# A change to a kernel

A Trainium2 kernel in Tile for eight cores. Each change is traced through the code before it is run; then its result is given, and at the end why.

## The inputs

From the reference program:

~~~python
kernel_name = 'mk_metaformer_d1_conv_nchw1024_568e23'
~~~

The reference program's inputs, by name, type and shape, before any split over the cores:

~~~text
x: bfloat16 [16, 1024, 12, 16]
L0_conv_cheb: bfloat16 [3, 1024, 1024]
L0_conv_W1: bfloat16 [12]
L0_conv_W2: bfloat16 [16, 12]
L0_conv_W3: bfloat16 [16]
L0_conv_bs: bfloat16 [1, 1024, 1024]
L0_conv_Vs: bfloat16 [1024, 1024]
L0_conv_U1: bfloat16 [1024]
L0_conv_U2: bfloat16 [16, 1024]
L0_conv_U3: bfloat16 [16]
L0_conv_be: bfloat16 [1, 12, 12]
L0_conv_Ve: bfloat16 [12, 12]
L0_conv_Theta: bfloat16 [3, 16, 16]
L0_ffn_W_base: bfloat16 [1024, 1024]
L0_ffn_b_base: bfloat16 [1024]
L0_ffn_gate_W: bfloat16 [10, 1024]
L0_ffn_gate_b: bfloat16 [10]
L0_ffn_lora_down: bfloat16 [10, 4, 1024]
L0_ffn_lora_up: bfloat16 [10, 1024, 4]
~~~

## The kernel

This version passes the check below. Lines that stand in the diff are not repeated here, as marked.

~~~python
from concourse import mybir
import concourse.bass as bass
from concourse.libnrt import PhysicalAddress
from concourse.masks import make_identity
from concourse.replica_groups import get_dma_mask_from_physical, logical_to_physical_core_id
ACT = mybir.ActivationFunctionType
OP = mybir.AluOpType
AX = mybir.AxisListType
ET = mybir.EngineType
BF = mybir.dt.bfloat16
F32 = mybir.dt.float32
PSUM = bass.MemoryType.PSUM
def input_shard_spec():
    return {"x": (("core_a", "core_b", "hbm"), None, None, None)}
def peer(arm, r):
    return logical_to_physical_core_id(arm.logical - arm.logical % 8 + r, arm.node_id_4)
def kernel(tc, ins, outs):
    nc = tc.nc
    x = ins["x"]
    full = lambda h: h[(slice(None),) * len(h.shape)]
    g = lambda n: full(ins["L0_conv_" + n])
    f = lambda n: full(ins["L0_ffn_" + n])
    out = outs[0]
    outv = out.rearrange("(r b) (p t) h w -> b p r (t h w)", b=2, t=8)
# ... lines 25 to 30 stand in the diff
        sm = es.enter_context(tc.tile_pool(name="sm", bufs=2))
        big = es.enter_context(tc.tile_pool(name="big", bufs=3, space=PSUM))
        acc = es.enter_context(tc.tile_pool(name="acc", bufs=2, space=PSUM))
# ... lines 34 to 39 stand in the diff
        gbr = cst.tile([1, 10], BF, name="gbr")
        bet = cst.tile([12, 12], BF, name="bet")
        ver = cst.tile([12, 12], BF, name="ver")
        bb = cst.tile([128, 8], BF, name="bb")
        sig = [reg.tile([128, 8, 1024], BF, name="sig%d" % b, offset=16384 * b) for b in range(2)]
        lupraw = reg.tile([106, 4096], BF, name="lupraw", offset=16384)
        glraw = reg.tile([50, 1024], BF, name="glraw", offset=24576)
        ust = reg.tile([17, 1024], BF, name="ust", offset=26624)
# ... lines 48 to 55 stand in the diff
        nc.gpsimd.dma_start(out=fst[:, 0:1], in_=g("U3").unsqueeze(1))
        nc.gpsimd.dma_start(out=fst[:, 1:2], in_=g("W3").unsqueeze(1))
        nc.sync.dma_start(out=w1r[:], in_=g("W1").unsqueeze(0))
# ... lines 59 to 176 stand in the diff
            nc.vector.tensor_reduce(em[:], ep[0:12, 0:12], axis=AX.X, op=OP.max, negate=True)
# ... lines 178 to 305 stand in the diff
            nc.vector.tensor_tensor(va[:], mb[:, 0:192], mb[:, 0:192], op=OP.mult)
# ... lines 307 to 329 stand in the diff
                nc.vector.tensor_scalar(n1[0:n], t8[0:n, 0:1], -1.0, None, op0=OP.mult)
                ex = sm.tile([128, 10], F32, name="ex")
                nc.scalar.activation(ex[0:n], lg[0:n], ACT.Exp, bias=n1[0:n], scale=1.0)
                mk = sm.tile([128, 10], F32, name="mk")
                nc.vector.tensor_scalar(mk[0:n], lg[0:n], t8[0:n, 1:2], None, op0=OP.is_ge)
                wu = sm.tile([128, 10], F32, name="wu")
                nc.vector.tensor_tensor(wu[0:n], ex[0:n], mk[0:n], op=OP.mult)
                ws = sm.tile([128, 1], F32, name="ws")
# ... lines 338 to 367 stand in the diff
                        dst = peer(arm, 0)
                        pa = PhysicalAddress.from_phys(dst, node_id=arm.node_id_4)
                        cc.remote_dma(land[:, arm.logical % 8 - 1], obf, remote_sem=cc.sems[0], pid=pa.pnc, routing_id=pa.rid, dma_engine_mask=get_dma_mask_from_physical(arm.pa.phys, dst))
                    else:
                        cc.wait_entry_barrier(synchronizes=[land[:]])
# ... lines 373 to 431 stand in the diff
~~~

## The check

Each version is built for the chip and then run in the instruction-level simulator with its race detector on. The run must end, and the outputs must be finite and agree with the reference within bounds. A version can fail by a data race, a semaphore race, a deadlock, NaN or inf, wrong values, a read of memory that it has not written, or a refusal by the build. The simulator fills memory that was never written with NaN and refuses most reads of bytes that still belong to an earlier tile. Tile gives a tile its slot at its first write; tiles of one tag take their slots in the order in which the code first writes them, while other ready work may be reordered; a deadlock over slots is found when the kernel is built.

## Change 1, to the kernel above

~~~diff
--- before.py
+++ after.py
@@ -25,6 +25,7 @@
     import contextlib
     es = contextlib.ExitStack()
     with es:
+        es.enter_context(tc.manual_schedule(engines={ET.PE, ET.DVE, ET.Activation, ET.Pool, ET.SP}))
         cst = es.enter_context(tc.tile_pool(name="cst", bufs=1))
         reg = es.enter_context(tc.tile_pool(name="reg", bufs=1))
         wk = es.enter_context(tc.tile_pool(name="wk", bufs=2))
@@ -34,6 +35,19 @@
         bigt = lambda: big.tile([128, 1024], F32, tag="big", name="bigt")
         trt = lambda: acc.tile([128, 1024], BF, tag="acc", name="trt")
         acct = lambda: acc.tile([128, 512], F32, tag="acc", name="acct")
+        idb = cst.tile([128, 128], BF, name="idb")
+        make_identity(nc, idb[:])
+        ones = cst.tile([128, 128], BF, name="ones")
+        nc.vector.memset(ones[:], 1.0)
+        nhalf = cst.tile([128, 1], F32, name="nhalf")
+        nc.vector.memset(nhalf[:], -0.5)
+        onesn = cst.tile([128, 128], BF, name="onesn")
+        nc.vector.memset(onesn[:], 1.0 / 1024.0)
+        dum = cst.tile([1, 2], F32, name="dum")
+        nc.vector.memset(dum[:], 0.0)
+        tsel = cst.tile([96, 2, 12], F32, name="tsel")
+        nc.vector.memset(tsel[:], 0.0)
+        nc.scalar.activation(dum[:, 1:2], dum[:, 0:1], ACT.Exp)
         xs = cst.tile([128, 2, 8, 192], BF, name="xs")
         fst = cst.tile([16, 62], BF, name="fst")
         w1r = cst.tile([1, 12], BF, name="w1r")
@@ -48,8 +62,8 @@
         vt = reg.tile([128, 8, 1024], BF, name="vt", offset=32768)
         cheb = cst.tile([128, 3, 8, 1024], BF, name="cheb")
         bst = cst.tile([128, 8, 1024], BF, name="bst", tag="bsw")
+        nc.scalar.dma_start(out=ust[1:17], in_=g("U2"))
         nc.sync.dma_start(out=xs[:, 0], in_=x[0].rearrange("(t p) a c -> p t (a c)", p=128))
-        nc.scalar.dma_start(out=ust[1:17], in_=g("U2"))
         nc.scalar.dma_start(out=ust[0:1], in_=g("U1").unsqueeze(0))
         nc.sync.dma_start(out=fst[:, 2:14], in_=g("W2"))
         nc.scalar.dma_start(out=fst[:, 14:62].rearrange("f (k o) -> f k o", k=3), in_=g("Theta").rearrange("k f o -> f k o"))
@@ -59,118 +73,137 @@
         nc.scalar.dma_start(out=bet[:], in_=g("be")[0])
         nc.sync.dma_start(out=ver[:], in_=g("Ve"))
         bsr = g("bs")[0].rearrange("(t p) m -> p t m", p=128)
-        for h in range(2):
+        def load_bs(h):
             nc.sync.dma_start(out=bst[:, :, 512 * h : 512 * h + 512], in_=bsr[:, :, 512 * h : 512 * h + 512])
+        load_bs(0)
         Vs = g("Vs")
         for t in range(8):
             nc.sync.dma_start_transpose(out=vt[:, t], in_=Vs[:, 128 * t : 128 * t + 128])
+        load_bs(1)
         chr_ = g("cheb").rearrange("k (t p) m -> p k t m", p=128)
         def load_cheb(q):
             for k in range(3):
                 nc.sync.dma_start(out=cheb[:, k, :, q * 256 : (q + 1) * 256], in_=chr_[:, k, :, q * 256 : (q + 1) * 256])
         load_cheb(0)
-        nc.sync.dma_start(out=xs[:, 1], in_=x[1].rearrange("(t p) a c -> p t (a c)", p=128))
-        for q in range(1, 4):
-            load_cheb(q)
         nc.gpsimd.dma_start(out=gbr[:], in_=f("gate_b").unsqueeze(0))
         nc.gpsimd.dma_start(out=bb[:], in_=f("b_base").rearrange("(p t) -> p t", t=8))
         nc.gpsimd.dma_start(out=glraw[0:10], in_=f("gate_W"))
         nc.gpsimd.dma_start(out=glraw[10:50], in_=f("lora_down").rearrange("e r d -> (e r) d"))
         for r in range(4):
             nc.gpsimd.dma_start(out=lupraw[32 * r : 32 * r + 10], in_=f("lora_up").rearrange("e o r -> e (o r)"))
-        idb = cst.tile([128, 128], BF, name="idb")
-        make_identity(nc, idb[:])
+        nc.sync.dma_start(out=xs[:, 1], in_=x[1].rearrange("(t p) a c -> p t (a c)", p=128))
+        for q in range(1, 4):
+            load_cheb(q)
+        xT = [cst.tile([97, 1024], BF, name="xT%d" % c) for c in range(2)]
+        nc.gpsimd.memset(xT[0][96:97], 1.0)
+        nc.gpsimd.memset(xT[1][96:97], 1.0)
+        pf = [cst.tile([96, 2, 3, 32], F32, name="pf%d" % c) for c in range(2)]
+        hw = [cst.tile([128, 4, 32], BF, name="hw%d" % c) for c in range(2)]
+        for c in range(2):
+            nc.gpsimd.memset(pf[c][:], 0.0)
+            nc.gpsimd.memset(hw[c][:], 0.0)
+        lupT = cst.tile([128, 1024], BF, name="lupT")
+        nc.gpsimd.memset(lupT[:], 0.0)
         idf = cst.tile([128, 128], F32, name="idf")
         nc.vector.tensor_copy(idf[:], idb[:])
-        ones = cst.tile([128, 128], BF, name="ones")
-        nc.vector.memset(ones[:], 1.0)
-        nhalf = cst.tile([128, 1], F32, name="nhalf")
-        nc.vector.memset(nhalf[:], -0.5)
-        onesn = cst.tile([128, 128], BF, name="onesn")
-        nc.vector.memset(onesn[:], 1.0 / 1024.0)
         a16 = cst.tile([128, 8], F32, name="a16")
         nc.vector.tensor_reduce(a16[:], idf[:].rearrange("p (a b) -> p a b", b=16), axis=AX.X, op=OP.add)
         fm = cst.tile([128, 16], F32, name="fm")
         nc.vector.tensor_reduce(fm[:], idf[:].rearrange("p (a b) -> p b a", b=16), axis=AX.X, op=OP.add)
-        tsel = cst.tile([96, 2, 12], F32, name="tsel")
-        nc.vector.memset(tsel[:], 0.0)
         for c in range(2):
             nc.vector.tensor_copy(tsel[:, c, 6 * c : 6 * c + 6], a16[0:96, 0:6])
         fmT = cst.tile([16, 6, 16], BF, name="fmT")
         nc.vector.tensor_copy(fmT[:], idb[0:16, 0:16].unsqueeze(1).to_broadcast([16, 6, 16]))
-        pst = acct()
-        nc.tensor.matmul(pst[0:96, 0:62], lhsT=fmT[:].rearrange("p a b -> p (a b)"), rhs=fst[:], start=True, stop=True)
-        nc.tensor.matmul(pst[0:128, 64:76], lhsT=ones[0:1, :], rhs=w1r[:], start=True, stop=True)
+        ut = cst.tile([128, 8, 17], BF, name="ut")
+        su = cst.tile([96, 17], F32, name="su")
         frep = cst.tile([96, 62], F32, name="frep")
-        nc.vector.tensor_copy(frep[:], pst[0:96, 0:62])
         w1b = cst.tile([96, 12], F32, name="w1b")
-        nc.vector.tensor_copy(w1b[:], pst[0:96, 64:76])
         u3s = cst.tile([96, 2, 12], F32, name="u3s")
-        nc.vector.tensor_scalar(u3s[:], tsel[:], frep[:, 0:1], None, op0=OP.mult)
-        vet_p = trt()
-        nc.tensor.transpose(vet_p[0:12, 0:12], ver[:], idb[0:12, 0:12])
         vet = cst.tile([12, 12], F32, name="vet")
-        nc.vector.tensor_copy(vet[:], vet_p[0:12, 0:12])
-        up = trt()
-        for t in range(8):
-            nc.tensor.transpose(up[:, t * 32 : t * 32 + 17], ust[:, 128 * t : 128 * t + 128], idb[0:17, 0:17])
-        ut = cst.tile([128, 8, 17], BF, name="ut")
-        nc.vector.tensor_copy(ut[:], up[:].rearrange("p (t c) -> p t c", c=32)[:, 0:8, 0:17])
-        sup = acct()
-        for t in range(8):
-            nc.tensor.matmul(sup[:, 0:17], lhsT=ones[:], rhs=ut[:, t], start=t == 0, stop=t == 7)
-        su = cst.tile([96, 17], F32, name="su")
-        nc.vector.tensor_copy(su[:], sup[0:96, 0:17])
-        lhsA = cst.tile([76, 1024], BF, name="lhsA")
-        rhsA = cst.tile([76, 1024], BF, name="rhsA")
-        nc.gpsimd.memset(lhsA[:], 0.0)
-        nc.gpsimd.memset(rhsA[:], 0.0)
+        def consts_a():
+            up = trt()
+            for t in range(8):
+                nc.tensor.transpose(up[:, t * 32 : t * 32 + 17], ust[:, 128 * t : 128 * t + 128], idb[0:17, 0:17])
+            nc.vector.tensor_copy(ut[:], up[:].rearrange("p (t c) -> p t c", c=32)[:, 0:8, 0:17])
+        def consts_b():
+            pst = acct()
+            nc.tensor.matmul(pst[0:96, 0:62], lhsT=fmT[:].rearrange("p a b -> p (a b)"), rhs=fst[:], start=True, stop=True)
+            nc.tensor.matmul(pst[0:128, 64:76], lhsT=ones[0:1, :], rhs=w1r[:], start=True, stop=True)
+            nc.vector.tensor_copy(frep[:], pst[0:96, 0:62])
+            nc.vector.tensor_copy(w1b[:], pst[0:96, 64:76])
+            nc.vector.tensor_scalar(u3s[:], tsel[:], frep[:, 0:1], None, op0=OP.mult)
+            vet_p = trt()
+            nc.tensor.transpose(vet_p[0:12, 0:12], ver[:], idb[0:12, 0:12])
+            nc.vector.tensor_copy(vet[:], vet_p[0:12, 0:12])
+            sup = acct()
+            for t in range(8):
+                nc.tensor.matmul(sup[:, 0:17], lhsT=ones[:], rhs=ut[:, t], start=t == 0, stop=t == 7)
+            nc.vector.tensor_copy(su[:], sup[0:96, 0:17])
+        lhsA = cst.tile([96, 1024], BF, name="lhsA")
+        rhsA = cst.tile([96, 1024], BF, name="rhsA")
+        Cs = [cst.tile([97, 576], BF, name="C%d" % c) for c in range(2)]
+        Y = [None, None]
         def front(b):
-            xT, mv, rs, nm = [], [], [], []
+            rs, nm = [], []
+            mv = sm.tile([96, 2, 2], F32, name="mv")
             for c in range(2):
                 xp = trt()
                 for t in range(8):
                     nc.tensor.transpose(xp[0:96, t * 128 : (t + 1) * 128], xs[:, b, t, 96 * c : 96 * c + 96], idb[:])
-                xc = cst.tile([97, 1024], BF, name="xT%d" % c, tag="xT%d" % c)
-                nc.scalar.copy(xc[0:96], xp[0:96])
-                nc.gpsimd.memset(xc[96:97], 1.0)
+                    if t == 3:
+                        yield
+                nc.scalar.copy(xT[c][0:96], xp[0:96])
                 st = sm.tile([96, 2, 6], F32, name="st")
                 nc.vector.bn_stats(st[:, 0], xp[0:96, 0:512])
                 nc.vector.bn_stats(st[:, 1], xp[0:96, 512:1024])
-                m = sm.tile([96, 2], F32, name="mv")
-                nc.vector.bn_aggr(m[:], st[:].rearrange("p a b -> p (a b)"))
-                r = sm.tile([96, 1], F32, name="rs")
-                nc.vector.tensor_scalar(r[:], m[:, 1:2], 1e-6, None, op0=OP.add)
-                nc.gpsimd.tensor_tensor(r[:], r[:], nhalf[0:96], op=OP.pow)
-                n = sm.tile([96, 1], F32, name="nm")
-                nc.vector.tensor_scalar(n[:], m[:, 0:1], -1.0, None, op0=OP.mult)
-                xT.append(xc), rs.append(r), nm.append(n)
+                nc.vector.bn_aggr(mv[:, c], st[:].rearrange("p a b -> p (a b)"))
+                yield
+            r2 = sm.tile([96, 2], F32, name="r2")
+            nc.vector.tensor_scalar(r2[:], mv[:, :, 1], 1e-6, None, op0=OP.add)
+            nc.gpsimd.tensor_tensor(r2[:], r2[:], nhalf[0:96].to_broadcast([96, 2]), op=OP.pow)
+            n2 = sm.tile([96, 2], F32, name="n2")
+            nc.vector.tensor_scalar(n2[:], mv[:, :, 0], -1.0, None, op0=OP.mult)
+            rs = [r2[:, c : c + 1] for c in range(2)]
+            nm = [n2[:, c : c + 1] for c in range(2)]
+            nb = sm.tile([96, 2], BF, name="nb")
+            nc.vector.tensor_copy(nb[:], n2[:])
+            if b == 0:
+                consts_b()
             gp = acct()
             for c in range(2):
                 for t in range(8):
                     nc.tensor.matmul(gp[0:96, 32 * c : 32 * c + 17], lhsT=xs[:, b, t, 96 * c : 96 * c + 96], rhs=ut[:, t], start=t == 0, stop=t == 7)
-            gl, da = [], []
-            for c in range(2):
-                gt = sm.tile([96, 17], F32, name="gt")
-                nc.vector.scalar_tensor_tensor(gt[:], su[:], nm[c][:], gp[0:96, 32 * c : 32 * c + 17], op0=OP.mult, op1=OP.add)
-                nc.vector.tensor_scalar(gt[:], gt[:], rs[c][:], None, op0=OP.mult)
+            yield
+            gt = sm.tile([96, 2, 17], F32, name="gt")
+            da = []
+            for c in range(2):
+                nc.vector.scalar_tensor_tensor(gt[:, c], su[:], nm[c], gp[0:96, 32 * c : 32 * c + 17], op0=OP.mult, op1=OP.add)
+            for c in range(2):
+                nc.vector.tensor_scalar(gt[:, c], gt[:, c], rs[c], None, op0=OP.mult)
                 d = sm.tile([96, 16], F32, name="da")
-                nc.vector.tensor_scalar(d[:], fm[0:96], gt[:, 0:1], None, op0=OP.mult)
-                gl.append(gt), da.append(d)
+                nc.vector.tensor_scalar(d[:], fm[0:96], gt[:, c, 0:1], None, op0=OP.mult)
+                da.append(d)
+            yield
+            yield
             hp = acct()
             for c in range(2):
                 nc.tensor.matmul(hp[0:16, 0:12], lhsT=da[c][:], rhs=tsel[:, c], start=c == 0, stop=c == 1)
             for c in range(2):
-                nc.tensor.matmul(hp[0:16, 16:28], lhsT=gl[c][:, 1:17], rhs=u3s[:, c], start=c == 0, stop=c == 1)
+                nc.tensor.matmul(hp[0:16, 16:28], lhsT=gt[:, c, 1:17], rhs=u3s[:, c], start=c == 0, stop=c == 1)
             ah = sm.tile([16, 28], F32, name="ah")
             nc.vector.tensor_copy(ah[:, 0:12], hp[0:16, 0:12])
             nc.vector.tensor_copy(ah[:, 16:28], hp[0:16, 16:28])
+            yield
+            yield
             pp = acct()
             nc.tensor.matmul(pp[0:12, 0:12], lhsT=ah[:, 0:12], rhs=ah[:, 16:28], start=True, stop=True)
             sg = sm.tile([12, 12], F32, name="sg")
             nc.vector.tensor_tensor(sg[:], pp[0:12, 0:12], bet[:], op=OP.add)
             nc.scalar.activation(sg[:], sg[:], ACT.Tanh, scale=0.5)
             nc.vector.tensor_scalar(sg[:], sg[:], 0.5, 0.5, op0=OP.mult, op1=OP.add)
+            yield
+            yield
+            yield
             ep = acct()
             nc.tensor.matmul(ep[0:12, 0:12], lhsT=sg[:], rhs=vet[:], start=True, stop=True)
             em = sm.tile([12, 1], F32, name="em")
@@ -178,128 +211,188 @@
             ee = sm.tile([12, 12], F32, name="ee")
             esum = sm.tile([12, 1], F32, name="esum")
             nc.scalar.activation(ee[:], ep[0:12, 0:12], ACT.Exp, bias=em[:], scale=1.0, accum_out=esum[:])
+            if b == 0:
+                nc.scalar.activation(dum[:, 1:2], dum[:, 0:1], ACT.Sigmoid)
             nc.vector.reciprocal(esum[:], esum[:])
             eb = sm.tile([12, 12, 16], F32, name="eb")
             nc.vector.tensor_scalar(eb[:], ee[:].unsqueeze(2).to_broadcast([12, 12, 16]), esum[:], None, op0=OP.mult)
+            yield
+            yield
+            yield
             rp = acct()
-            er, PLf, PLh, PLl = [], [], [], []
             for c in range(2):
                 nc.tensor.matmul(rp[0:96, 16 * c : 16 * c + 12], lhsT=eb[:, 6 * c : 6 * c + 6].rearrange("p a b -> p (a b)"), rhs=idf[0:12, 0:12], start=True, stop=True)
-            for c in range(2):
-                e = sm.tile([96, 12], F32, name="er")
-                nc.vector.tensor_scalar(e[:], rp[0:96, 16 * c : 16 * c + 12], rs[c][:], None, op0=OP.mult)
-                ew = sm.tile([96, 12], F32, name="ew")
-                ewr = sm.tile([96, 1], F32, name="ewr")
-                nc.vector.tensor_tensor(ew[:], e[:], w1b[:], op=OP.mult)
-                nc.vector.tensor_reduce(ewr[:], ew[:], axis=AX.X, op=OP.add)
-                pf = sm.tile([96, 4, 32], F32, name="pf")
-                nc.gpsimd.memset(pf[:], 0.0)
-                nc.vector.tensor_scalar(pf[:, 0:2, 0:12], frep[:, 2:14].unsqueeze(1).to_broadcast([96, 2, 12]), ewr[:], None, op0=OP.mult)
-                nc.vector.tensor_scalar(pf[:, 2:4, 0:12], e[:].unsqueeze(1).to_broadcast([96, 2, 12]), frep[:, 1:2], None, op0=OP.mult)
-                ph = sm.tile([96, 128], BF, name="ph")
-                pf2 = pf[:].rearrange("p a b -> p (a b)")
-                nc.vector.tensor_copy(ph[:], pf2)
-                pl = sm.tile([96, 128], BF, name="pl")
-                nc.vector.tensor_tensor(pl[:], pf2, ph[:], op=OP.subtract)
-                er.append(e), PLf.append(pf2), PLh.append(ph), PLl.append(pl)
-            bp = acct()
-            for c in range(2):
-                nc.tensor.matmul(bp[:, 0:1], lhsT=PLf[c], rhs=nm[c][:], start=c == 0, stop=c == 1)
-            bl = sm.tile([128, 1], F32, name="bl")
-            nc.vector.tensor_copy(bl[:], bp[:, 0:1])
-            lp = bigt()
-            for h in range(2):
-                hs = slice(h * 512, (h + 1) * 512)
-                i = 0
-                for c in range(2):
-                    for P in (PLh, PLl):
-                        nc.tensor.matmul(lp[:, hs], lhsT=P[c][:], rhs=xT[c][0:96, hs], start=i == 0, stop=i == 3)
-                        i += 1
-            nc.scalar.activation(lhsA[0:44], lp[0:44], ACT.Identity, bias=bl[0:44], scale=1.0)
-            rtmp = wk.tile([128, 1024], BF, name="rtmp", tag="eT")
-            nc.scalar.activation(rhsA[0:44], lp[64:108], ACT.Identity, bias=bl[64:108], scale=1.0)
-            nc.scalar.activation(rtmp[64:76], lp[64:76], ACT.Identity, bias=bl[64:76], scale=1.0)
-            nc.vector.tensor_copy(lhsA[64:76], lhsA[0:12])
-            nc.vector.scalar_tensor_tensor(lhsA[32:44], lp[32:44], bl[32:44], lhsA[32:44], op0=OP.add, op1=OP.subtract)
-            nc.vector.scalar_tensor_tensor(rhsA[64:76], lp[64:76], bl[64:76], rtmp[64:76], op0=OP.add, op1=OP.subtract)
-            return xT, er, nm
-        def makeC(xT, er, nm):
-            C = []
-            for c in range(2):
-                cc = cst.tile([97, 576], BF, name="C%d" % c, tag="C%d" % c)
+            er = sm.tile([96, 2, 12], F32, name="er")
+            ew = sm.tile([96, 2, 12], F32, name="ew")
+            ewr = sm.tile([96, 2], F32, name="ewr")
+            for c in range(2):
+                nc.vector.tensor_scalar(er[:, c], rp[0:96, 16 * c : 16 * c + 12], rs[c], None, op0=OP.mult)
+            nc.vector.tensor_tensor(ew[:], er[:], w1b[:].unsqueeze(1).to_broadcast([96, 2, 12]), op=OP.mult)
+            nc.vector.tensor_reduce(ewr[:], ew[:], axis=AX.X, op=OP.add)
+            ph, pl = [], []
+            for c in range(2):
+                nc.vector.tensor_scalar(pf[c][:, 0, :, 0:12], frep[:, 2:14].unsqueeze(1).to_broadcast([96, 3, 12]), ewr[:, c : c + 1], None, op0=OP.mult)
+                nc.vector.tensor_scalar(pf[c][:, 1, :, 0:12], er[:, c].unsqueeze(1).to_broadcast([96, 3, 12]), frep[:, 1:2], None, op0=OP.mult)
+                h_ = sm.tile([96, 2, 96], BF, name="ph")
+                l_ = sm.tile([96, 2, 96], BF, name="pl")
+                pfv = pf[c][:].rearrange("p a r k -> p a (r k)")
+                nc.vector.tensor_copy(h_[:], pfv)
+                nc.vector.tensor_tensor(l_[:], pfv, h_[:], op=OP.subtract)
+                ph.append(h_), pl.append(l_)
+            for c in range(2):
                 for k in range(3):
                     nc.gpsimd.tensor_tensor(
-                        cc[0:96, 192 * k : 192 * (k + 1)].rearrange("p (u o) -> p u o", o=16),
-                        er[c][:].unsqueeze(2).to_broadcast([96, 12, 16]),
+                        Cs[c][0:96, 192 * k : 192 * (k + 1)].rearrange("p (u o) -> p u o", o=16),
+                        er[:, c].unsqueeze(2).to_broadcast([96, 12, 16]),
                         frep[:, 14 + 16 * k : 30 + 16 * k].unsqueeze(1).to_broadcast([96, 12, 16]),
                         op=OP.mult,
                     )
-                C.append(cc)
-            nb = sm.tile([96, 2], BF, name="nb")
-            for c in range(2):
-                nc.vector.tensor_copy(nb[:, c : c + 1], nm[c][:])
+            for _ in range(6 * b):
+                yield
+            bp = acct()
+            for a in range(2):
+                for c in range(2):
+                    nc.tensor.matmul(bp[0:96, a : a + 1], lhsT=pf[c][:, a].rearrange("p r k -> p (r k)"), rhs=nm[c], start=c == 0, stop=c == 1)
+            bl = sm.tile([96, 2], F32, name="bl")
+            nc.vector.tensor_copy(bl[:], bp[0:96, 0:2])
+            for h in range(2):
+                hs = slice(h * 512, (h + 1) * 512)
+                lp = bigt()
+                for a in range(2):
+                    for c in range(2):
+                        for P in (ph, pl):
+                            nc.tensor.matmul(lp[0:96, 512 * a : 512 * a + 512], lhsT=P[c][:, a], rhs=xT[c][0:96, hs], start=(c == 0 and P is ph), stop=(c == 1 and P is pl))
+                            yield
+                L, R = lp[:, 0:512], lp[:, 512:1024]
+                nc.scalar.activation(lhsA[:, hs], L[0:96], ACT.Identity, bias=bl[:, 0:1], scale=1.0)
+                nc.scalar.activation(rhsA[:, hs], R[0:96], ACT.Identity, bias=bl[:, 1:2], scale=1.0)
+                nc.vector.scalar_tensor_tensor(lhsA[32:44, hs], L[32:44], bl[32:44, 0:1], lhsA[32:44, hs], op0=OP.add, op1=OP.subtract)
+                nc.vector.scalar_tensor_tensor(rhsA[64:76, hs], R[64:76], bl[64:76, 1:2], rhsA[64:76, hs], op0=OP.add, op1=OP.subtract)
+                if b == 0:
+                    yield
             for h in range(2):
                 bp2 = acct()
                 for c in range(2):
-                    nc.tensor.matmul(bp2[96:97, 0:288], lhsT=nb[:, c : c + 1], rhs=C[c][0:96, 288 * h : 288 * h + 288], start=c == 0, stop=c == 1, tile_position=(0, 96))
-                nc.vector.tensor_copy(C[1][96:97, 288 * h : 288 * h + 288], bp2[96:97, 0:288])
-            return C
-        def yproj(xT, C):
-            y = cst.tile([128, 8, 3, 192], BF, name="ysb", tag="ysb")
+                    nc.tensor.matmul(bp2[96:97, 0:288], lhsT=nb[:, c : c + 1], rhs=Cs[c][0:96, 288 * h : 288 * h + 288], start=c == 0, stop=c == 1, tile_position=(0, 96))
+                yield
+                nc.vector.tensor_copy(Cs[1][96:97, 288 * h : 288 * h + 288], bp2[96:97, 0:288])
+        def yproj(b):
+            y = Y[b] = cst.tile([128, 8, 3, 192], BF, name="ysb%d" % b, tag="ysb")
             for t in range(8):
-                yp = bigt()
+                yv = y[:, t].rearrange("p k a -> p (k a)")
                 for h in range(2):
+                    yp = acct()
                     ns = slice(288 * h, 288 * h + 288)
                     ts = slice(128 * t, 128 * t + 128)
-                    nc.tensor.matmul(yp[:, 512 * h : 512 * h + 288], lhsT=xT[0][0:96, ts], rhs=C[0][0:96, ns], start=True, stop=False)
-                    nc.tensor.matmul(yp[:, 512 * h : 512 * h + 288], lhsT=xT[1][0:97, ts], rhs=C[1][0:97, ns], start=False, stop=True)
-                nc.scalar.copy(y[:, t].rearrange("p k a -> p (k a)").rearrange("p (h n) -> p h n", h=2), yp[:].rearrange("p (h n) -> p h n", h=2)[:, :, 0:288])
-            return y
+                    nc.tensor.matmul(yp[:, 0:288], lhsT=xT[0][0:96, ts], rhs=Cs[0][0:96, ns], start=True, stop=False)
+                    nc.tensor.matmul(yp[:, 0:288], lhsT=xT[1][0:97, ts], rhs=Cs[1][0:97, ns], start=False, stop=True)
+                    nc.scalar.copy(yv[:, ns], yp[:, 0:288])
+                    if b == 0 or h:
+                        yield
+        def prods0():
+            for t in range(0, 8, 2):
+                zp = bigt()
+                for u in range(2):
+                    us = slice(512 * u, 512 * u + 512)
+                    nc.tensor.matmul(zp[:, us], lhsT=idb[:], rhs=bst[:, t + u, 0:512], start=True, stop=False)
+                    nc.tensor.matmul(zp[:, us], lhsT=lhsA[0:76, 128 * (t + u) : 128 * (t + u) + 128], rhs=rhsA[0:76, 0:512], start=False, stop=True)
+                nc.scalar.activation(sig[0][:, t : t + 2, 0:512], zp[:].rearrange("p (u n) -> p u n", u=2), ACT.Sigmoid)
+                yield
         def prods(b, h):
             hs = slice(h * 512, (h + 1) * 512)
             for t in range(0, 8, 2):
                 zp = bigt()
                 for u in range(2):
-                    nc.tensor.matmul(zp[:, 512 * u : 512 * u + 512], lhsT=lhsA[:, 128 * (t + u) : 128 * (t + u) + 128], rhs=rhsA[:, hs], start=True, stop=True)
-                nc.vector.tensor_tensor(sig[b][:, t : t + 2, hs], zp[:].rearrange("p (u n) -> p u n", u=2), bst[:, t : t + 2, hs], op=OP.add)
-            for t in range(0, 8, 4):
-                nc.scalar.activation(sig[b][:, t : t + 4, hs], sig[b][:, t : t + 4, hs], ACT.Sigmoid)
-        def stile(b, s):
+                    nc.tensor.matmul(zp[:, 512 * u : 512 * u + 512], lhsT=lhsA[0:76, 128 * (t + u) : 128 * (t + u) + 128], rhs=rhsA[0:76, hs], start=True, stop=True)
+                    yield
+                sv = sig[b][:, t : t + 2, hs]
+                nc.vector.tensor_tensor(sv, zp[:].rearrange("p (u n) -> p u n", u=2), bst[:, t : t + 2, hs], op=OP.add)
+                if b == 0:
+                    nc.scalar.activation(sv, sv, ACT.Sigmoid)
+                    if t == 6:
+                        nc.scalar.activation(dum[:, 1:2], dum[:, 0:1], ACT.Exp)
+                else:
+                    yield
+        def sigs(b, h):
+            sv = sig[b][:, :, 512 * h : 512 * h + 512]
+            nc.scalar.activation(sv[:, 0:4], sv[:, 0:4], ACT.Sigmoid)
+            nc.scalar.activation(sv[:, 4:8], sv[:, 4:8], ACT.Sigmoid)
+            nc.scalar.activation(dum[:, 1:2], dum[:, 0:1], ACT.Exp)
+            yield
+        ED, MR = {}, {}
+        def S(i):
+            b, s = divmod(i, 8)
             sp = bigt()
             vs = slice(128 * s, 128 * s + 128)
             for t in range(8):
                 for h in range(2):
                     hs = slice(h * 512, (h + 1) * 512)
                     nc.tensor.matmul(sp[:, hs], lhsT=sig[b][:, t, vs], rhs=vt[:, t, hs], start=t == 0, stop=t == 7)
+                yield
             nmx = sm.tile([128, 1], F32, name="nmx")
             nc.vector.tensor_reduce(nmx[:], sp[:], axis=AX.X, op=OP.max, negate=True)
             eT = wk.tile([128, 1024], BF, name="eT")
-            den = sm.tile([128, 1], F32, name="den", bufs=3)
+            den = sm.tile([128, 1], F32, name="den", bufs=4)
             nc.scalar.activation(eT[:], sp[:], ACT.Exp, bias=nmx[:], scale=1.0, accum_out=den[:])
+            E = wk.tile([128, 8, 128], BF, name="E")
+            nc.sync.dma_start_transpose(out=E[:], in_=eT[:])
+            ED[i] = E, den
+        def Mk(i):
+            E, den = ED.pop(i)
+            s = i % 8
+            M = wk.tile([128, 3, 8, 128], BF, name="M", bufs=3)
+            vs = slice(128 * s, 128 * s + 128)
+            nc.gpsimd.tensor_tensor(M[:, 2], E[:], cheb[:, 2, :, vs], op=OP.mult)
             rd = sm.tile([128, 1], F32, name="rd", bufs=4)
             nc.vector.reciprocal(rd[:], den[:])
-            E = wk.tile([128, 8, 128], BF, name="E")
-            nc.sync.dma_start_transpose(out=E[:], in_=eT[:])
-            M = wk.tile([128, 3, 8, 128], BF, name="M", bufs=3)
-            for k in range(3):
+            for k in range(2):
                 nc.vector.tensor_tensor(M[:, k], E[:], cheb[:, k, :, vs], op=OP.mult)
-            return M, rd
-        def ctile(b, s, M, rd, y, xx, x1A):
+            MR[i] = M, rd
+        xx = [wk.tile([128, 8, 2, 192], BF, name="xx%d" % b, bufs=1) for b in range(2)]
+        x1A = [wk.tile([128, 8, 192], BF, name="x1A%d" % b, bufs=1) for b in range(2)]
+        def conv(i):
+            b, s = divmod(i, 8)
+            M, rd = MR.pop(i)
             cp = acct()
-            i = 0
+            n = 0
             for k in range(3):
                 for t in range(8):
-                    nc.tensor.matmul(cp[:, 0:192], lhsT=M[:, k, t], rhs=y[:, t, k], start=i == 0, stop=i == 23)
-                    i += 1
+                    nc.tensor.matmul(cp[:, 0:192], lhsT=M[:, k, t], rhs=Y[b][:, t, k], start=n == 0, stop=n == 23)
+                    n += 1
+                    if n % 5 == 0:
+                        yield
             cr = sm.tile([128, 192], F32, name="cr")
             nc.scalar.activation(cr[:], cp[:, 0:192], ACT.Relu, scale=rd[:])
-            nc.vector.tensor_tensor(xx[:, s, 0], cr[:], xs[:, b, s], op=OP.add)
-            nc.scalar.activation(xx[:, s, 1], xx[:, s, 0], ACT.Square)
-            nc.sync.dma_start(out=x1A[16 * s : 16 * s + 16], in_=xx[:, s, 0])
-        def ffn_a(xx):
+            nc.vector.tensor_tensor(xx[b][:, s, 0], cr[:], xs[:, b, s], op=OP.add)
+            nc.scalar.activation(xx[b][:, s, 1], xx[b][:, s, 0], ACT.Square)
+            nc.sync.dma_start(out=x1A[b][16 * s : 16 * s + 16], in_=xx[b][:, s, 0])
+        glt = cst.tile([128, 8, 50], BF, name="glt")
+        gbb = cst.tile([128, 10], F32, name="gbb")
+        bbf = cst.tile([128, 8], F32, name="bbf")
+        def gates():
+            glp = trt()
+            for s in range(8):
+                nc.tensor.transpose(glp[:, s * 64 : s * 64 + 50], glraw[:, 128 * s : 128 * s + 128], idb[0:50, 0:50])
+            gbp = acct()
+            nc.tensor.matmul(gbp[:, 0:10], lhsT=ones[0:1, :], rhs=gbr[:], start=True, stop=True)
+            yield
+            nc.vector.tensor_copy(glt[:], glp[:].rearrange("p (s c) -> p s c", c=64)[:, 0:8, 0:50])
+            nc.vector.tensor_copy(gbb[:], gbp[:, 0:10])
+            nc.vector.tensor_copy(bbf[:], bb[:])
+            for r in range(4):
+                nc.gpsimd.tensor_copy(lupT[32 * r : 32 * r + 10], lupraw[32 * r : 32 * r + 10].rearrange("e (o r) -> e o r", r=4)[:, :, r])
+                yield
+        wt = cst.tile([128, 8, 1024], BF, name="wt", tag="bsw")
+        def wload():
+            for t in range(8):
+                nc.sync.dma_start_transpose(out=wt[:, t], in_=f("W_base")[:, 128 * t : 128 * t + 128])
+            yield
+        def ffn(b):
             mq = acct()
             for s in range(8):
-                nc.tensor.matmul(mq[:, 0:384], lhsT=onesn[:], rhs=xx[:, s].rearrange("p a b -> p (a b)"), start=s == 0, stop=s == 7)
+                nc.tensor.matmul(mq[:, 0:384], lhsT=onesn[:], rhs=xx[b][:, s].rearrange("p a b -> p (a b)"), start=s == 0, stop=s == 7)
+                if s % 3 == 2:
+                    yield
             mb = sm.tile([128, 384], F32, name="mb", bufs=1)
             nc.vector.tensor_copy(mb[:], mq[:, 0:384])
             va = sm.tile([128, 192], F32, name="va", bufs=1)
@@ -307,23 +400,29 @@
             nc.vector.tensor_tensor(va[:], mb[:, 192:384], va[:], op=OP.subtract)
             nc.vector.tensor_scalar(va[:], va[:], 0.0, 1e-5, op0=OP.max, op1=OP.add)
             nc.scalar.activation(va[:], va[:], ACT.Sqrt)
-            nc.vector.reciprocal(va[:], va[:])
+            nc.scalar.activation(dum[:, 1:2], dum[:, 0:1], ACT.Exp)
             mbb = sm.tile([128, 2, 192], BF, name="mbb", bufs=1)
             nc.vector.tensor_copy(mbb[:, 0], mb[:, 0:192])
+            xn = wk.tile([128, 8, 192], BF, name="xn", bufs=1)
+            nc.vector.tensor_tensor(xn[:], xx[b][:, :, 0], mbb[:, 0].unsqueeze(1).to_broadcast([128, 8, 192]), op=OP.subtract)
+            for _ in range(6):
+                yield
+            nc.vector.reciprocal(va[:], va[:])
             nc.vector.tensor_copy(mbb[:, 1], va[:])
-            xn = wk.tile([128, 8, 192], BF, name="xn", bufs=1)
             for s in range(0, 8, 4):
-                nc.vector.tensor_tensor(xn[:, s : s + 4], xx[:, s : s + 4, 0], mbb[:, 0].unsqueeze(1).to_broadcast([128, 4, 192]), op=OP.subtract)
                 nc.vector.tensor_tensor(xn[:, s : s + 4], xn[:, s : s + 4], mbb[:, 1].unsqueeze(1).to_broadcast([128, 4, 192]), op=OP.mult)
-            return xn
-        def ffn_g(xn):
-            hT = sm.tile([128, 192], BF, name="hT", bufs=1)
-            for (o, n) in ((0, 128), (128, 64)):
+            for _ in range(5):
+                yield
+            hT = sm.tile([128, 192], BF, name="hT", bufs=2)
+            lgs, gps = [], []
+            for c, (o, n) in enumerate(((0, 128), (128, 64))):
                 gp = acct()
                 for s in range(8):
                     nc.tensor.matmul(gp[0:n, 0:50], lhsT=xn[:, s, o : o + n], rhs=glt[:, s], start=s == 0, stop=s == 7)
+                ga = sm.tile([128, 50], F32, name="ga")
+                nc.vector.tensor_copy(ga[0:n], gp[0:n, 0:50])
                 lg = sm.tile([128, 10], F32, name="lg")
-                nc.vector.tensor_tensor(lg[0:n], gp[0:n, 0:10], gbb[0:n], op=OP.add)
+                nc.vector.tensor_tensor(lg[0:n], ga[0:n, 0:10], gbb[0:n], op=OP.add)
                 t8 = sm.tile([128, 8], F32, name="t8")
                 nc.vector.max(t8[0:n], lg[0:n])
                 n1 = sm.tile([128, 1], F32, name="n1")
@@ -338,30 +437,55 @@
                 nc.vector.tensor_reduce(ws[0:n], wu[0:n], axis=AX.X, op=OP.add)
                 nc.vector.reciprocal(ws[0:n], ws[0:n])
                 nc.vector.tensor_scalar(wu[0:n], wu[0:n], ws[0:n], 0.25, op0=OP.mult, op1=OP.mult)
-                hw = sm.tile([128, 4, 32], BF, name="hw")
-                nc.gpsimd.memset(hw[:], 0.0)
                 nc.vector.tensor_tensor(
-                    hw[0:n, :, 0:10].rearrange("p r e -> p e r"),
-                    gp[0:n, 10:50].rearrange("p (e r) -> p e r", r=4),
+                    hw[c][0:n, :, 0:10].rearrange("p r e -> p e r"),
+                    ga[0:n, 10:50].rearrange("p (e r) -> p e r", r=4),
                     wu[0:n].unsqueeze(2).to_broadcast([n, 10, 4]),
                     op=OP.mult,
                 )
-                hp = trt()
-                nc.tensor.transpose(hp[:, 0:n], hw[0:n].rearrange("p r e -> p (r e)"), idb[0:n, 0:n])
-                nc.scalar.copy(hT[:, o : o + n], hp[:, 0:n])
-            return hT
-        def ffn_o(b, xn, hT, x1A):
-            ob = wk.tile([128, 8, 192], BF, name="ob")
-            for to in range(8):
-                fp = acct()
+                yield
+            ob = wk.tile([128, 8, 192], BF, name="ob", bufs=1) if b == 0 else reg.tile([128, 8, 192], BF, name="ob1", offset=43008)
+            def base(to, fp):
                 for s in range(8):
                     nc.tensor.matmul(fp[:, 0:192], lhsT=wt[:, s, to::8], rhs=xn[:, s], start=s == 0, stop=False)
+                    if s % 4 == 3:
+                        yield
+            def fin(to, fp):
                 nc.tensor.matmul(fp[:, 0:192], lhsT=lupT[:, to::8], rhs=hT[:], start=False, stop=True)
-                nc.vector.scalar_tensor_tensor(ob[:, to], fp[:, 0:192], bbf[:, to : to + 1], x1A[:, to], op0=OP.add, op1=OP.add)
-            return ob
-        def ship(b, ob):
+                nc.vector.scalar_tensor_tensor(ob[:, to], fp[:, 0:192], bbf[:, to : to + 1], x1A[b][:, to], op0=OP.add, op1=OP.add)
+            def trans():
+                for c, (o, n) in enumerate(((0, 128), (128, 64))):
+                    hp = trt()
+                    nc.tensor.transpose(hp[:, 0:n], hw[c][0:n].rearrange("p r e -> p (r e)"), idb[0:n, 0:n])
+                    nc.vector.tensor_copy(hT[:, o : o + n], hp[:, 0:n])
+            if b == 0:
+                for _ in range(10):
+                    yield
+                trans()
+                for _ in range(3):
+                    yield
+                for to in range(8):
+                    fp = acct()
+                    yield from base(to, fp)
+                    fin(to, fp)
+            else:
+                fps = [bigt() for _ in range(3)]
+                fpl = [fps[to // 2][:, 512 * (to % 2) : 512 * (to % 2) + 192] for to in range(6)]
+                for to in range(6):
+                    yield from base(to, fpl[to])
+                trans()
+                for to in range(6):
+                    fin(to, fpl[to])
+                for to in range(6, 8):
+                    fp = acct()
+                    yield from base(to, fp)
+                    fin(to, fp)
+            OB[b] = ob
+        OB = {}
+        def ship(b):
             land = reg.tile([128, 7, 1536], BF, name="land%d" % b, offset=21504 * b)
-            obf = ob[:].rearrange("p t a -> p (t a)")
+            obf = OB[b][:].rearrange("p t a -> p (t a)")
+            nc.sync.dma_start(out=outv[b][:, 0], in_=obf)
             with tc.collective(replica_groups=[list(range(8))], shared_outs=[land[:]], sems=1, stream="s%d" % b) as cc:
                 for arm in tc.SwitchCoreId([ET.Pool, ET.SP], n=128):
                     if arm.logical % 8:
@@ -373,59 +497,47 @@
                         tot = sum(bin(get_dma_mask_from_physical(peer(arm, r), arm.pa.phys)).count("1") for r in range(1, 8))
                         cc.wait_inc(cc.sems[0], tot, acquire=[land[:]])
                         nc.sync.dma_start(out=outv[b][:, 1:8], in_=land[:])
-            nc.sync.dma_start(out=outv[b][:, 0], in_=obf)
-        fr0 = front(0)
-        prods(0, 0)
-        C0 = makeC(*fr0)
-        St = {}
-        St[0, 0] = stile(0, 0)
-        prods(0, 1)
-        glp = trt()
-        for s in range(8):
-            nc.tensor.transpose(glp[:, s * 64 : s * 64 + 50], glraw[:, 128 * s : 128 * s + 128], idb[0:50, 0:50])
-        glt = cst.tile([128, 8, 50], BF, name="glt")
-        nc.vector.tensor_copy(glt[:], glp[:].rearrange("p (s c) -> p s c", c=64)[:, 0:8, 0:50])
-        lupT = cst.tile([128, 1024], BF, name="lupT")
-        nc.gpsimd.memset(lupT[:], 0.0)
-        for r in range(4):
-            nc.gpsimd.tensor_copy(lupT[32 * r : 32 * r + 10], lupraw[32 * r : 32 * r + 10].rearrange("e (o r) -> e o r", r=4)[:, :, r])
-        gbp = acct()
-        nc.tensor.matmul(gbp[:, 0:10], lhsT=ones[0:1, :], rhs=gbr[:], start=True, stop=True)
-        gbb = cst.tile([128, 10], F32, name="gbb")
-        nc.vector.tensor_copy(gbb[:], gbp[:, 0:10])
-        bbf = cst.tile([128, 8], F32, name="bbf")
-        nc.vector.tensor_copy(bbf[:], bb[:])
-        xx = [wk.tile([128, 8, 2, 192], BF, name="xx%d" % b, bufs=1) for b in range(2)]
-        x1A = [wk.tile([128, 8, 192], BF, name="x1A%d" % b, bufs=1) for b in range(2)]
-        St[0, 1] = stile(0, 1)
-        y = yproj(fr0[0], C0)
-        for s in range(8):
-            if s + 2 < 8:
-                St[0, s + 2] = stile(0, s + 2)
-            else:
-                St[1, s - 6] = stile(1, s - 6)
-            ctile(0, s, *St.pop((0, s)), y, xx[0], x1A[0])
-            if s == 1:
-                fr1 = front(1)
-                C1 = makeC(*fr1)
-            if s == 3:
-                prods(1, 0)
-                prods(1, 1)
-                wt = cst.tile([128, 8, 1024], BF, name="wt", tag="bsw")
-                for t in range(8):
-                    nc.sync.dma_start_transpose(out=wt[:, t], in_=f("W_base")[:, 128 * t : 128 * t + 128])
-        y = yproj(fr1[0], C1)
-        for s in range(8):
-            if s + 2 < 8:
-                St[1, s + 2] = stile(1, s + 2)
-            ctile(1, s, *St.pop((1, s)), y, xx[1], x1A[1])
-            if s == 3:
-                xn0 = ffn_a(xx[0])
-                hT0 = ffn_g(xn0)
-            if s == 5:
-                ob0 = ffn_o(0, xn0, hT0, x1A[0])
-        ship(0, ob0)
-        xn1 = ffn_a(xx[1])
-        hT1 = ffn_g(xn1)
-        ob1 = ffn_o(1, xn1, hT1, x1A[1])
-        ship(1, ob1)
+        sides = []
+        def drain(n=None):
+            while sides if n is None else len(sides) > n:
+                try:
+                    next(sides[0])
+                except StopIteration:
+                    sides.pop(0)
+        def step():
+            while sides:
+                try:
+                    next(sides[0])
+                    return
+                except StopIteration:
+                    sides.pop(0)
+        def run(gen):
+            for _ in gen:
+                step()
+        consts_a()
+        sides += [front(0), prods0()]
+        drain()
+        sides += [prods(0, 1), yproj(0), gates()]
+        run(S(0))
+        run(S(1))
+        drain(1)
+        Mk(0)
+        sides += [front(1), prods(1, 0), prods(1, 1), sigs(1, 0), sigs(1, 1), wload()]
+        for i in range(16):
+            if i == 6:
+                drain()
+            if i == 8:
+                sides += [yproj(1), ffn(0)]
+            if i + 2 < 16:
+                run(S(i + 2))
+            if i + 1 < 16:
+                Mk(i + 1)
+            if i == 8:
+                drain(1)
+            if i == 15:
+                drain()
+            run(conv(i))
+        ship(0)
+        sides.append(ffn(1))
+        drain()
+        ship(1)
~~~

### Trace

1. Hunks in order.
 - `tc.manual_schedule(...)` on five engines.
 - Constants (`idb`, `ones`, `nhalf`, `onesn`, `tsel`) move up; `dum` is new.
 - Loads are reordered: `ust` first, `load_bs(0)`, `vt`, `load_bs(1)`.
 - `xT`, `pf`, `hw`, `lupT`, `Cs` become persistent tiles with memsets. `lhsA`/`rhsA` become 96 rows and lose theirs.
 - `front`, `yproj`, `prods`, `S`, `conv`, `gates`, `wload`, `ffn` become generators sharing tags `big` (3 slots) and `acc` (2 slots).
 - `prods0` is new; k=2 of `M` moves to GpSimd.
 - `ob1` lies in `reg` at 43008; the local store in `ship` moves up. The driver interleaves `sides[0]` with `S`/`conv`.

2. Under a fixed order, a slot wait is safe if it points to work earlier in the order. `acc` has 2 slots. In `front(1)`, `xp`, `gp`, `hp`, `pp`, `ep`, `rp`, `bp`, `bp2` each have their reads written before the next `acct()`, so one is live beside `cp`. `bp2` spans a yield, and its copy comes before the next `bp2`. In `ffn(0)`, `mq` is read into `mb` before `gp`, and `gp` is copied to `ga` at once. `fp` plus `cp` makes two. `trans()` takes `hp` twice, the first copied to `hT` before the second. All fit.

3. `gates` holds `glp` and `gbp` together over a yield. Can `cp` be a third? During `run(S(0))`, `run(S(1))` there are 16 steps. `prods(0,1)` yields 8 and `yproj(0)` yields 16, so `gates` has not started. `drain(1)` finishes `yproj(0)` and stops with `gates` left. At i=0, `run(S(2))` gives 8 steps; `gates` needs 5 yields, so it ends before `conv(0)` takes `cp`.

4. `big`: one `sp` beside one `zp` or `lp`, against 3 slots. `ffn(1)` takes three `bigt()` after `S(15)`; its last two outputs use `acct()`. PSUM is 3×2+2 = 8 banks.

5. Order of data. `sig[0]` columns 0:512 come from `prods0`, drained before `S(0)`. Columns 512: come from `prods(0,1)`, finished before `S(4)` at i=2. `S(8)` at i=6 follows `drain()`, so `front(1)`, both `prods(1,*)`, both `sigs` and `wload` are written first. `front(1)` rewrites `xT`, `Cs` and `lhsA` only after `yproj(0)` and `prods(0,1)` in program order.

6. `ysb` has one slot. Does `yproj(1)` overwrite `Y[0]` too early? It joins at i=8, after `conv(7)`, the last reader of `Y[0]`. `if i == 8: drain(1)` completes it before `conv(8)`. `ffn(0)` starts after that, with `xx[0]` and `x1A[0]` already written.

7. wk rings: at `S(i+2)`, `E(i+1)` still awaits `Mk(i+1)`, while `E(i)` was consumed; two of two slots. `M(i)` and `M(i+1)` are live, of three. `den` holds two of four, `rd` two of four.

8. `lhsA` without its memset: who writes rows 12:32, 44:64 and 76:96? `pf[c]` is memset to 0 and only columns 0:12 of each 32 are written. So `lp[0:96]` and `bl` are zero there, and `nc.scalar.activation(lhsA[:, hs], L[0:96], ...)` writes all 96 rows. Rows 32:44 then become L minus hi, and `rhsA` rows 64:76 R minus hi. The 76-row product is hi·hi + lo·hi + hi·lo, the same sum as before.

9. Accumulation groups: `lp` has one per bank (a=0, a=1), `start` only on c=0 with `ph`. `bp` runs a=0 to its stop before a=1 starts, so the clear of the whole bank, as the Trainium skill describes on the PSUM page, harms no open group. In `ffn(1)` each of six outputs has its own bank, `start` at s=0, stop in `fin`. `prods0` opens with `idb`×`bst` and adds the lhsA product; the identity returns `bst`, so sigmoid sees the same z.

10. Operands. The two `scalar_tensor_tensor` fixes take one PSUM input, and SBUF inputs starting at 32 or 64 alike; this meets the one-PSUM-input rule of the PSUM page and the same-quadrant rule of the Trainium skill's VectorE page. GpSimd work (`pow`, `Cs`, `M[:, 2]`, `lupT`) has SBUF operands only. `nhalf[0:96].to_broadcast([96, 2])` and `w1b` broadcasts have matching shapes. `ew` [96,2,12] reduces to `ewr` [96,2].

11. Persistent rows: `xT[1][96:97]` = 1.0 is never overwritten since the copy goes to `xT[c][0:96]`. `Cs[1][96:97]` is filled from `bp2` in both 288 halves before `yproj`. `hw[c]` keeps zeros in columns 10:32, and 0:10 are rewritten for rows 0:n.

12. `reg` bytes: `land0` 0–21504, `land1` 21504–43008, `ob1` 43008–46080. `vt` 32768–49152 is last read in `S(15)`, before `ffn(1)`. `lupraw`, `glraw` and `ust` lie under `sig1`; `gates` and `consts_a` read them before `prods(1,0)` writes it. No overlap is read late.

13. SBUF growth: `ob` falls from two slots to one, −3072 B. Added: `pf` 512, `ph`/`pl` 512, `hT` 384, `ga` about 448, and small tiles about 350, near 2200 B. The total does not grow over the passing version.

14. SP order: the `E` transposes and `x1A` stores wait only on earlier work. All `dma_start_transpose` calls are on SP, so there is one transposing stream. In `ship`, the local store only reads `obf`, and its DRAM slice 0 is disjoint from `1:8`. `ffn(1)` uses neither SP nor Pool, so core 0's wait does not hold `ffn(1)`.

15. Weighing: every dependence points backward in program order, so the fixed order makes no cycle. The riskiest new access is `ob1` with `land1` over `vt`, closed by `sides.append(ffn(1))` after the loop. Next is `yproj(1)` over the single `ysb` slot, closed by `if i == 8`. No fault was found; the forecast is a pass, with residual risk in the collective lines and the manual schedule.

Verdict before the run: it passes the check (chance of passing: 80 in 100).

### Result

The version passed the check.

## Why change 1 passed

A near version produced NaN or inf:

~~~text
concourse.bass_interp.WorkerFailure: Worker process crashed during simulation: 1 (exit code 1), 2 (exit code 1), 3 (exit code 1), 4 (exit code 1), 5 (exit code 1), 6 (exit code 1), 7 (exit code 1), 8 (exit code 1)
Worker 1 raised bass_rust.NonfiniteError: dt.float32@dum_125_set:[[2, 1], [1, 1]]_acted has 1 nonfinite elements, 100%
(The other workers' errors are in this exception's `raised`, and on stderr.)
~~~

From that version to this one:

~~~diff
--- before.py
+++ after.py
@@ -48,5 +48,5 @@
         tsel = cst.tile([96, 2, 12], F32, name="tsel")
         nc.vector.memset(tsel[:], 0.0)
-        nc.scalar.activation(dum[:, 0:1], dum[:, 0:1], ACT.Exp)
+        nc.scalar.activation(dum[:, 1:2], dum[:, 0:1], ACT.Exp)
         xs = cst.tile([128, 2, 8, 192], BF, name="xs")
         fst = cst.tile([16, 62], BF, name="fst")
@@ -213,5 +213,5 @@
             nc.scalar.activation(ee[:], ep[0:12, 0:12], ACT.Exp, bias=em[:], scale=1.0, accum_out=esum[:])
             if b == 0:
-                nc.scalar.activation(dum[:, 1:2], dum[:, 1:2], ACT.Sigmoid)
+                nc.scalar.activation(dum[:, 1:2], dum[:, 0:1], ACT.Sigmoid)
             nc.vector.reciprocal(esum[:], esum[:])
             eb = sm.tile([12, 12, 16], F32, name="eb")
@@ -311,5 +311,5 @@
                     nc.scalar.activation(sv, sv, ACT.Sigmoid)
                     if t == 6:
-                        nc.scalar.activation(dum[:, 0:1], dum[:, 0:1], ACT.Exp)
+                        nc.scalar.activation(dum[:, 1:2], dum[:, 0:1], ACT.Exp)
                 else:
                     yield
@@ -318,5 +318,5 @@
             nc.scalar.activation(sv[:, 0:4], sv[:, 0:4], ACT.Sigmoid)
             nc.scalar.activation(sv[:, 4:8], sv[:, 4:8], ACT.Sigmoid)
-            nc.scalar.activation(dum[:, 0:1], dum[:, 0:1], ACT.Exp)
+            nc.scalar.activation(dum[:, 1:2], dum[:, 0:1], ACT.Exp)
             yield
         ED, MR = {}, {}
@@ -401,5 +401,5 @@
             nc.vector.tensor_scalar(va[:], va[:], 0.0, 1e-5, op0=OP.max, op1=OP.add)
             nc.scalar.activation(va[:], va[:], ACT.Sqrt)
-            nc.scalar.activation(dum[:, 0:1], dum[:, 0:1], ACT.Exp)
+            nc.scalar.activation(dum[:, 1:2], dum[:, 0:1], ACT.Exp)
             mbb = sm.tile([128, 2, 192], BF, name="mbb", bufs=1)
             nc.vector.tensor_copy(mbb[:, 0], mb[:, 0:192])
~~~

The easiest place to break was the chain of scratch activations on `dum`. Every printed Exp on it reads `dum[:, 0:1]` and writes `dum[:, 1:2]`, and column 0 is written only by `nc.vector.memset(dum[:], 0.0)`. Each Exp therefore yields exp(0) = 1, however often it runs.

The near version wrote Exp back into column 0, so the value compounded. The kernel issues it once at the start, once in `prods(0, 1)` at `t == 6`, once in each of `sigs(1, 0)` and `sigs(1, 1)`, and once in each of `ffn(0)` and `ffn(1)`: six in all. From 0 the values are 1, about 2.72, about 15.2 and about 3.8e6. The fifth, in `ffn(0)`, overflows fp32. The message names `dum` with one nonfinite element; that this is the fifth Exp is likely, since no call is named.

The deciding rule comes from the message and code together: the simulator rejects a nonfinite activation result, even in scratch. No printed line outside these scratch activations reads `dum`.

The other main risks are closed by lines too: `if i == 8:` holds `yproj(1)` until after `conv(7)`, and `sides.append(ffn(1))` puts `ob1` after `S(15)`.

The trace in hindsight. The forecast was right. Two steps hold small slips that do not touch the result. Step 1 lists `Cs` among the tiles with memsets and `wload` among the generators sharing `big` and `acc`. No printed line memsets `Cs`, which is safe because `Cs[0]` is read only in rows 0:96 and row 96 of `Cs[1]` is filled from `bp2`; `wload` takes no PSUM tile. Step 9's "same z" holds only up to rounding: before, z was written to the bfloat16 `sig` tile ahead of Sigmoid, while `prods0` applies Sigmoid to the F32 sum in PSUM. Steps 2 to 7 and 12 carried it: yields, slots and `reg` offsets recount as written (8 and 16 yields, 8 banks, `ob1` ending at 46080). The main gap is an omission: `dum` appears only in step 1 as new, and its repeated Exp was never iterated, though the near version failed exactly there. Step 15's riskiest access was therefore not the place the near run exposes.

The pass settles, for the simulator, the doubts about the manual order and the collective lines, on which step 14 partly rested. How either behaves on a chip is not run.

To carry over. When a change adds dummy activations to scratch, check whether input and output are the same element and iterate the value over every call; keep the input in an element that only a memset writes.
